# A change to a kernel

A Trainium2 kernel in raw Bass. Each change is traced through the code before it is run; then its result is given, and at the end why.

## The inputs

From the reference program:

~~~python
kernel_name = 'mk_seq_preln_d1_jaxref_r8_8e1583'
~~~

The reference program's inputs, by name, type and shape:

~~~text
L0_attn_x: float32 [16, 256, 128]
L0_attn_Wq: float32 [128, 128]
L0_attn_bq: float32 [128]
L0_attn_Wk: float32 [128, 128]
L0_attn_bk: float32 [128]
L0_attn_Wv: float32 [128, 128]
L0_attn_bv: float32 [128]
L0_attn_Wo: float32 [128, 128]
L0_attn_bo: float32 [128]
L0_ffn_Wg: float32 [128, 8]
L0_ffn_Ws1: float32 [128, 256]
L0_ffn_Ws3: float32 [128, 256]
L0_ffn_Ws2: float32 [256, 128]
L0_ffn_We1: float32 [8, 128, 256]
L0_ffn_We3: float32 [8, 128, 256]
L0_ffn_We2: float32 [8, 256, 128]
~~~

## The kernel

This version passes the check below. Parts that the changes do not touch are left out, as marked.

~~~python
from contextlib import ExitStack
import concourse.bass as bass
from concourse import mybir
ALU = mybir.AluOpType
ACT = mybir.ActivationFunctionType
AX = mybir.AxisListType
F32 = mybir.dt.float32
F32R = mybir.dt.float32r
P = 128
NB = 16
S = 256
D = 128
H = 16
DH = 8
G = 4
J = 4
TT = S // P
NT = NB * TT
F = 256
FH = F // P
NE = 8
NEX = NE + 1
CH = 512
NCH = NB * S // CH
CT = CH // P
KA = 96
KB = 104
NBUF = 3
SCALE = float(DH) ** -0.5
EPS = 1e-5
C_ROPE = 0
C_IDENT = C_ROPE + 2 * S
C_MASK = C_IDENT + P
C_ALL = C_MASK + J
def layer_kernel(nc, x, w_att, b_cols, bv, bo, Wg, w_up, w_down, const, out):
    with ExitStack() as ctx:
        def sb(name, shape, dt=F32):
            return ctx.enter_context(nc.sbuf_tensor(name, shape, dt))
        def sem(name):
            return ctx.enter_context(nc.semaphore(name))
        X = sb("X", [P, NT, D])
        cst = sb("cst", [P, C_ALL])
        wraw = sb("wraw", [P, 6, D])
# ... lines 44 to 46 left out
        stat = sb("stat", [P, TT, 6])
        mv = sb("mv", [P, TT, 2])
        veps = sb("veps", [P, TT])
        rstd = sb("rstd", [P, TT])
        halves = sb("halves", [P, TT])
        stat2 = sb("stat2", [P, TT, 6])
        mv2 = sb("mv2", [P, TT, 2])
        veps2 = sb("veps2", [P, TT])
        rstd2 = sb("rstd2", [P, TT])
        xn = sb("xn", [P, TT, D])
        xn2 = sb("xn2", [P, TT, D])
# ... lines 58 to 60 left out
        HL = sb("HL", [P, 2, 2, S], F32R)
        QK = sb("QK", [P, NBUF, 2, G, S], F32R)
        KZ = sb("KZ", [P, NBUF, G, J, S], F32R)
        VX = sb("VX", [P, NBUF, TT, H, 32])
        MX = sb("MX", [P, TT, H])
        MHL = sb("MHL", [P, TT, G, 2, J], F32R)
        MT = sb("MT", [32, S], F32R)
        PR = sb("PR", [P, 8, TT, S])
        UT = sb("UT", [P, G, S])
# ... lines 70 to 73 left out
        XH = sb("XH", [P, NB * S], F32R)
        XL = sb("XL", [P, NB * S], F32R)
        GE = sb("GE", [P, NT, NE])
        WHL = sb("WHL", [P, NT, 2, NE], F32R)
        WC = sb("WC", [P, CT, 2 * NE])
# ... lines 79 to 82 left out
        UPW, DNW = NEX * 2 * F, NEX * FH * D
# ... lines 84 to 87 left out
        SEL = qk_flat[0:2 * NE, 2 * DNW:2 * DNW + NE * P].rearrange("p (e m) -> p e m", e=NE)
        WT = qk_flat[0:2 * NE, 2 * DNW + NE * P:2 * DNW + NE * P + CH]
# ... lines 90 to 93 left out
        def rtile(n, width=NE):
            return vx_flat[:, n * NT * NE:n * NT * NE + NT * width].rearrange("p (t e) -> p t e", t=NT)
        gate, rank, wsel, wpart = rtile(0), rtile(1), rtile(2), rtile(3)
        beats = vx_flat[:, 4 * NT * NE:12 * NT * NE].rearrange("p (t e j) -> p t e j", t=NT, e=NE)
        wsum, wrec = GE[:, :, 0:1], GE[:, :, 1:2]
        ps = ctx.enter_context(nc.psum_tensor("ps", [P, 8, 512], F32))
        SA, SB, PU, PM = 0, 2, 5, 6
        ld = sem("ld")
        wld = sem("wld")
        xld = sem("xld")
        setup_dve = sem("setup_dve")
        setup_pool = sem("setup_pool")
        ve1 = sem("ve1"); ve2 = sem("ve2"); st1 = sem("st1"); mv1 = sem("mv1"); rs1 = sem("rs1")
        st2 = sem("st2"); mvs2 = sem("mvs2"); rs2 = sem("rs2")
        xn_ok = sem("xn_ok")
        xn2_ok = sem("xn2_ok")
        xt_ok = sem("xt_ok")
        xnT_ok = sem("xnT_ok")
# ... lines 112 to 114 left out
        bo_ok = sem("bo_ok")
# ... lines 116 to 119 left out
        mx_ok = sem("mx_ok")
        mh_ok = sem("mh_ok"); ml_ok = sem("ml_ok")
        mt_ok = sem("mt_ok")
# ... lines 123 to 133 left out
        wo_ok = sem("wo_ok")
        x2_ok = sem("x2_ok")
        xt2_ok = sem("xt2_ok"); xf_ok = sem("xf_ok"); xh_ok = sem("xh_ok"); xl_ok = sem("xl_ok")
# ... lines 137 to 150 left out
        HV = NEX * FH
        G0, U0, Y0, M0 = 0, 2, 4, 5
        rope = cst[:, C_ROPE:C_ROPE + 2 * S].rearrange("p (a t) -> p a t", a=2)
        ident = cst[:, C_IDENT:C_IDENT + P]
        def mask(j):
            return cst[:, C_MASK + j:C_MASK + j + 1]
        x_v = x.rearrange("b (a p) d -> p (b a) d", p=P)
        out_v = out.rearrange("b (a p) d -> p (b a) d", p=P)
        XLOADS = 4
        per_load = NT // XLOADS
        NLD = 6
        STACKS = 3 * G
        def wrow_bank(e):
            return M0 + (e % 2 if e < 3 else (e + 1) % 2)
        def tiles(b):
            return bass.ds(b * TT, TT)
        def stages(i):
            return (0 <= i + 2 < NB, 0 <= i + 1 < NB, 0 <= i < NB, 0 <= i - 1 < NB, 0 <= i - 2 < NB)
        def run(eng, iteration):
            first = NBUF - 1
            turns = (NB - 3 - first) // NBUF
            for i in range(-2, first):
                iteration(i, i % NBUF, stages(i), i)
            with eng.Fori(first, first + (turns - 1) * NBUF + 1, NBUF) as base:
                for r in range(NBUF):
                    iteration(base + r, (first + r) % NBUF, (True,) * 5, first)
            for i in range(first + turns * NBUF, NB + 2):
                iteration(i, i % NBUF, stages(i), i)
        block = ctx.enter_context(nc.Block())
        @block.sync
        def _(sp):
            for n in range(XLOADS):
                part = slice(n * per_load, (n + 1) * per_load)
                sp.dma_start(X[:, part, :], x_v[:, part, :]).then_inc(xld, 16)
            sp.dma_start(wraw[:, :, :], w_att.rearrange("p (n d) -> p n d", n=6)).then_inc(ld, 16)
            sp.dma_start(cst[:, :], const).then_inc(ld, 16)
            sp.dma_start(wg[:, :], Wg).then_inc(ld, 16)
            sp.dma_start(bcol[:, :], b_cols).then_inc(ld, 16)
            for n, b in enumerate((bv, bo)):
                sp.dma_start(brow[:, n, :], b.rearrange("(o d) -> o d", o=1).broadcast_to([P, D])).then_inc(ld, 16)
            sp.dma_start(up_raw[:, :, :], w_up).then_inc(wld, 16)
            sp.dma_start(dn_raw[:, :, :, :], w_down).then_inc(wld, 16)
            def iteration(i, ph, has, _):
                front, _, scores, _, _ = has
                if scores:
                    sp.wait_ge(mts_ok, i + 1)
                    for g in range(G):
                        sp.dma_start(QK[KA:KB, ph, 0, g, :].bitcast(F32), MT[8 * g:8 * g + 8, :].bitcast(F32)).then_inc(sh_ok, 16)
                if front:
                    f, pf = i + 2, (ph + 2) % NBUF
                    sp.wait_ge(lo_ok, f + 1)
                    flat = HL[:, :, :, :].rearrange("p a b t -> p (a b) t")
                    for r, (q, k) in enumerate(((0, 2), (1, 2), (0, 3))):
                        for g in range(G):
                            sp.dma_start(QK[32 * r:32 * r + 32, pf, :, g, :].bitcast(F32),
                                         flat[32 * g:32 * g + 32, q:k + 1:k - q, :].bitcast(F32)).then_inc(qk_ok, 16)
            run(sp, iteration)
            def store(c):
                sp.wait_ge(y_ok, c + 1)
                sp.dma_start(out_v[:, bass.ds(c * CT, CT), :], X[:, bass.ds(c * CT, CT), :]).then_inc(out_ok, 16)
            with sp.Fori(0, NCH, 1) as c:
                store(c)
            sp.wait_ge(out_ok, 16 * NCH)
        @block.gpsimd
        def _(pool):
            pool.memset(VX[:, :, :, :, :], 0.0).then_inc(setup_pool, 1)
            pool.wait_ge(setup_pool, 1)
            pool.memset(VX[:, :, :, :, DH:DH + 1], 1.0).then_inc(setup_pool, 1)
            pool.wait_ge(ld, 16 * NLD)
            pool.wait_ge(setup_dve, NBUF + 1)
            def root(b, v, r, ready, done):
                pool.wait_ge(ready, b + 1)
                pool.tensor_tensor(r[:, :], v[:, :], halves[:, :], op=ALU.pow).then_inc(done, 1)
            root(0, veps, rstd, ve1, rs1)
            def iteration(i, ph, has, _):
                front, _, _, _, gates = has
                if gates:
                    root(i - 2, veps2, rstd2, ve2, rs2)
                if front:
                    f, pf = i + 2, (ph + 2) % NBUF
                    pool.wait_ge(xn_ok, f + 1)
                    pool.tensor_tensor(X[:, tiles(f), :], X[:, tiles(f), :],
                                       brow[:, 1:2, :].broadcast_to([P, TT, D]), op=ALU.add).then_inc(bo_ok, 1)
                    pool.wait_ge(rk_ok, f + 1)
                    pool.wait_ge(rq_ok, f + 1)
                    pool.tensor_tensor(rc[:, :, :], rc[:, :, :], rs[:, :, :], op=ALU.add).then_inc(rot_ok, 1)
                    pool.wait_ge(hi_ok, f + 1)
                    pool.tensor_tensor(HL[:, :, 1, :], rc[:, :, :], HL[:, :, 0, :].bitcast(F32),
                                       op=ALU.subtract).then_inc(lo_ok, 1)
                if gates:
                    t = i - 2
                    pool.wait_ge(xh_ok, t + 1)
                    tok = bass.ds(t * S, S)
                    pool.tensor_tensor(XL[:, tok], xf[:, :], XH[:, tok].bitcast(F32),
                                       op=ALU.subtract).then_inc(xl_ok, 1)
                if front:
                    pool.wait_ge(qk_ok, 16 * STACKS * (f + 1))
                    if not isinstance(i, int) or i + 3 < NB:
                        root(i + 3, veps, rstd, ve1, rs1)
                    for j in range(J):
                        last = pool.tensor_scalar(KZ[:, pf, :, j, :], QK[:, pf, 1, :, :].bitcast(F32),
                                                  mask(j), 1.0, ALU.mult, ALU.mult)
                    last.then_inc(kz_ok, 1)
            run(pool, iteration)
            pool.wait_ge(sb_ok, NB * H)
            for e in range(NEX):
                pool.wait_ge(wh_ok, e + 1)
                pool.tensor_tensor(w_up_part[1][:, e, :], up_raw[:, e, :], w_up_part[0][:, e, :].bitcast(F32),
                                   op=ALU.subtract)
                pool.tensor_tensor(w_dn_part[1][:, e, :, :], dn_raw[:, e, :, :],
                                   w_dn_part[0][:, e, :, :].bitcast(F32), op=ALU.subtract).then_inc(wl_ok, 1)
            def chunk(c):
                for q in range(FH, HV):
                    e = q // FH
                    pool.wait_ge(h_ok, c * HV + q - 1)
                    pool.wait_ge(wb_ok, c * NE + e)
                    pool.wait_ge(si_ok, c * HV + q + 1)
                    pool.tensor_tensor(silw[:, q % 2, :], silu[:, q % 2, :], wrow[:, (e - 1) % 2, :],
                                       op=ALU.mult).then_inc(sw_ok, 1)
            chunk(0)
            with pool.Fori(1, NCH, 1) as c:
                chunk(c)
        @block.scalar
        def _(act):
            def evac_heads(b, half):
                act.wait_ge(pv_ok, b * G + 2 * half + 2)
                if half == 0 and (not isinstance(b, int) or b >= 1):
                    act.wait_ge(un_ok, b * TT)
                act.activation(UT[:, 2 * half:2 * half + 2, :], ps[:, PU, :].rearrange("p (g t) -> p g t", g=2),
                               ACT.Copy).then_inc(ut_ok, 1)
            def iteration(i, ph, has, _):
                front, _, scores, tail, gates = has
                if tail:
                    evac_heads(i - 1, 1)
                if front:
                    f = i + 2
                    act.wait_ge(xt_ok, f + 1)
                    if not isinstance(i, int) or f >= 1:
                        act.wait_ge(v_ok, f)
                    act.activation(xnT[:, :], ps[:, PM + 1, 0:S], ACT.Copy).then_inc(xnT_ok, 1)
                side = []
                def hi_part():
                    f = i + 2
                    act.wait_ge(rot_ok, f + 1)
                    if not isinstance(i, int) or f >= 1:
                        act.wait_ge(qk_ok, 16 * STACKS * f)
                    act.activation(HL[:, :, 0, :], rc[:, :, :], ACT.Copy).then_inc(hi_ok, 1)
                def second_norm():
                    t = i - 2
                    act.wait_ge(xt2_ok, t + 1)
                    if not isinstance(i, int) or t >= 1:
                        act.wait_ge(xl_ok, t)
                    act.activation(xf[:, :], ps[:, PM + 1, 0:S], ACT.Copy).then_inc(xf_ok, 1)
                    act.wait_ge(xf_ok, t + 1)
                    act.activation(XH[:, bass.ds(t * S, S)], xf[:, :], ACT.Copy).then_inc(xh_ok, 1)
                def gate_exp():
                    t = i - 2
                    act.wait_ge(g_ok, t + 1)
                    act.activation(GE[:, tiles(t), :], ps[:, PM, 0:TT * NE].rearrange("p (a e) -> p a e", a=TT),
                                   ACT.Exp, scale=-1.0).then_inc(ge_ok, 1)
                def att_evac():
                    t = i - 1
                    act.wait_ge(at_ok, t + 1)
                    act.activation(attT[:, :], ps[:, PM + 1, 0:S], ACT.Copy).then_inc(atT_ok, 1)
                after = {}
                if front:
                    after[4] = hi_part
                if gates:
                    after[5] = second_norm
                    after[7] = gate_exp
                if tail:
                    after[11] = att_evac
                for h in range(H):
                    if scores:
                        n = i * H + h
                        act.wait_ge(sb_ok, n + 1)
                        if h % G == 0 and (not isinstance(i, int) or H * i + h >= 8):
                            act.wait_ge(pv_ok, i * G + h // G - 1)
                        act.activation(PR[:, h % 8, :, :],
                                       ps[:, SB + (ph + h) % 3, :].rearrange("p (a t) -> p a t", a=TT),
                                       ACT.Exp, scale=SCALE).then_inc(ex_ok, 1)
                        if h == 9:
                            evac_heads(i, 0)
                    if h in after:
                        after[h]()
# ... lines 336 to 344 left out
            def hidden_hi(n, q):
                if not isinstance(n, int) or n >= 3:
                    act.wait_ge(dn_ok, n - 2)
                act.wait_ge(h_ok, n + 1)
                act.activation(hid_part[:, q % 3, 0, :], hid[:, q % 2, :], ACT.Copy).then_inc(hh_ok, 1)
            def sum_out(c):
                if not isinstance(c, int) or c >= 1:
                    act.wait_ge(y_t, c)
                act.wait_ge(dn_ok, c * HV + HV)
                act.activation(yT, ps[:, Y0, :], ACT.Copy).then_inc(yT_ok, 1)
# ... lines 355 to 374 left out
            with act.Fori(1, NCH, 1) as c:
                chunk(c)
            hidden_hi(NCH * HV - 1, HV - 1)
            sum_out(NCH - 1)
        @block.vector
        def _(dve):
            dve.wait_ge(ld, 16 * NLD)
            dve.memset(halves[:, :], -0.5).then_inc(setup_dve, 1)
            for n in range(NBUF):
                dve.memset(QK[KA:P, n, 1, :, :].bitcast(F32), 1.0).then_inc(setup_dve, 1)
            def norm_stats(src, st, s_st):
                for a in range(TT):
                    last = dve.bn_stats(st[:, a, :], src[:, a, :])
                last.then_inc(s_st, 1)
            def norm_mean(b, st, m, v, s_mv, done):
                for a in range(TT):
                    last = dve.bn_aggr(m[:, a, :], st[:, a, :])
                last.then_inc(s_mv, 1)
                dve.wait_ge(s_mv, b + 1)
                dve.tensor_scalar(v[:, :], m[:, :, 1:2].rearrange("p a o -> p (a o)"), EPS, None,
                                  ALU.add).then_inc(done, 1)
            def norm_apply(src, dst, b, m, r, s_rs, done):
                dve.wait_ge(s_rs, b + 1)
                for a in range(TT):
                    last = dve.tensor_scalar(dst[:, a, :], src[:, a, :], m[:, a, 0:1], r[:, a:a + 1],
                                             ALU.subtract, ALU.mult)
                last.then_inc(done, 1)
            def first_apply(f, static):
                if not static:
                    dve.wait_ge(xt_ok, f)
                norm_apply(X[:, tiles(f), :], xn, f, mv, rstd, rs1, xn_ok)
            dve.wait_ge(xld, 16 * XLOADS)
            norm_stats(X[:, tiles(0), :], stat, st1)
            dve.wait_ge(st1, 1)
            norm_mean(0, stat, mv, veps, mv1, ve1)
            first_apply(0, True)
            def iteration(i, ph, has, lowest):
                front, maxima, scores, tail, gates = has
                more = front and (not isinstance(i, int) or i + 3 < NB)
                def reduce(u):
                    if not maxima:
                        return
                    a = i + 1
                    dve.wait_ge(sa_ok, a * H + u + 1)
                    hp, qt = u // 2, u % 2
                    dve.tensor_reduce(MX[:, qt, 2 * hp:2 * hp + 2],
                                      ps[:, SA + u % 2, :].rearrange("p (h k) -> p h k", h=2),
                                      op=ALU.max, axis=AX.X).then_inc(mx_ok, 1)
                def rope_mul(n, wait, bank_, done):
                    f = i + 2
                    dve.wait_ge(wait, f + 1)
                    if n == 0 and (not isinstance(i, int) or f >= 1):
                        dve.wait_ge(lo_ok, f)
                    dve.scalar_tensor_tensor(rc[:, n, :], ps[:, PM + bank_, 0:S], bcol[:, 2 * n:2 * n + 1],
                                             rope[:, 0, :], op0=ALU.add, op1=ALU.mult)
                    dve.scalar_tensor_tensor(rs[:, n, :], ps[:, PM + bank_, S:2 * S], bcol[:, 2 * n + 1:2 * n + 2],
                                             rope[:, 1, :], op0=ALU.add, op1=ALU.mult).then_inc(done, 1)
                def values():
                    f, pf = i + 2, (ph + 2) % NBUF
                    dve.wait_ge(v_ok, f + 1)
                    if not isinstance(i, int) or i >= 1:
                        dve.wait_ge(pv_ok, i * G)
                    dve.tensor_tensor(VX[:, pf, :, :, 0:DH],
                                      ps[:, PM, 0:S].rearrange("p (a h d) -> p a h d", a=TT, h=H),
                                      brow[:, 0:1, :].rearrange("p o (h d) -> p o h d", h=H)
                                      .broadcast_to([P, TT, H, DH]), op=ALU.add).then_inc(vx_ok, 1)
                def normalise(a):
                    t = i - 1
                    bk_ = PM + 1 - a
                    u = ps[:, bk_, :].rearrange("p (h c) -> p h c", h=H)
                    dve.wait_ge(un_ok, t * TT + a + 1)
                    dve.reciprocal(rden[:, a, :], u[:, :, DH:DH + 1].rearrange("p h o -> p (h o)")).then_inc(rd_ok, 1)
                    dve.wait_ge(rd_ok, t * TT + a + 1)
                    if a == 0 and (not isinstance(i, int) or t >= 1):
                        dve.wait_ge(at_ok, t)
                    dve.tensor_tensor(att[:, a, :].rearrange("p (h d) -> p h d", h=H), u[:, :, 0:DH],
                                      rden[:, a, :].rearrange("p (h o) -> p h o", o=1).broadcast_to([P, H, DH]),
                                      op=ALU.mult).then_inc(att_ok, 1)
                if scores:
                    dve.wait_ge(mt_ok, i + 1)
                    if not isinstance(i, int) or i >= 1:
                        dve.wait_ge(sh_ok, 16 * G * i)
                    dve.tensor_copy(MT[:, :], ps[0:32, PM, 0:S]).then_inc(mts_ok, 1)
                reduce(0); reduce(1)
                if front:
                    rope_mul(0, q_ok, 0, rq_ok)
                reduce(2); reduce(3)
                if front:
                    rope_mul(1, k_ok, 1, rk_ok)
                if gates:
                    gt = i - 2
                    if not isinstance(i, int) or gt >= 1:
                        dve.wait_ge(xt2_ok, gt)
                    norm_apply(X[:, tiles(gt), :], xn2, gt, mv2, rstd2, rs2, xn2_ok)
                reduce(4); reduce(5)
                if front:
                    values()
                reduce(6); reduce(7)
                reduce(8)
                if more:
                    norm_stats(X[:, tiles(i + 3), :], stat, st1)
                if tail:
                    normalise(0)
                if more:
                    dve.wait_ge(st1, i + 4)
                reduce(9)
                if more:
                    norm_mean(i + 3, stat, mv, veps, mv1, ve1)
                if tail:
                    normalise(1)
                reduce(10); reduce(11)
                reduce(12); reduce(13)
                if tail:
                    t = i - 1
                    dve.wait_ge(wo_ok, t + 1)
                    dve.wait_ge(bo_ok, t + 1)
                    dve.tensor_tensor(X[:, tiles(t), :], ps[:, PM, 0:S].rearrange("p (a d) -> p a d", a=TT),
                                      X[:, tiles(t), :], op=ALU.add).then_inc(x2_ok, 1)
                    dve.wait_ge(x2_ok, t + 1)
                reduce(14)
                if tail:
                    norm_stats(X[:, tiles(i - 1), :], stat2, st2)
                    dve.wait_ge(st2, i)
                reduce(15)
                if tail:
                    norm_mean(i - 1, stat2, mv2, veps2, mvs2, ve2)
                if more:
                    first_apply(i + 3, False)
                if maxima:
                    a = i + 1
                    dve.wait_ge(mx_ok, a * H + H)
                    if not isinstance(i, int) or a >= 1:
                        dve.wait_ge(mt_ok, a)
                    m = MX[:, :, :].rearrange("p a (g j) -> p a g j", g=G)
                    dve.tensor_scalar(MHL[:, :, :, 0, :], m, -1.0, None, ALU.mult).then_inc(mh_ok, 1)
                    dve.wait_ge(mh_ok, a + 1)
                    for qt in range(TT):
                        last = dve.scalar_tensor_tensor(
                            MHL[:, qt, :, 1, :], m[:, qt, :, :], -1.0, MHL[:, qt, :, 0, :].bitcast(F32),
                            op0=ALU.mult, op1=ALU.subtract)
                    last.then_inc(ml_ok, 1)
            run(dve, iteration)
            steps = [0]
            def step(ins):
                steps[0] += 1
                ins.then_inc(rt, 1)
                dve.wait_ge(rt, steps[0])
            dve.wait_ge(sb_ok, NB * H)
            dve.wait_ge(kz_ok, NB)
            dve.tensor_tensor(SEL, ident[0:2 * NE, 0:NE].rearrange("p (e o) -> p e o", o=1)
                              .broadcast_to([2 * NE, NE, P]),
                              ident[0:2 * NE, NE:2 * NE].rearrange("p (e o) -> p e o", o=1)
                              .broadcast_to([2 * NE, NE, P]), op=ALU.add).then_inc(sel_ok, 1)
            dve.wait_ge(pv_ok, NB * G)
            dve.wait_ge(ge_ok, NB)
# ... lines 530 to 547 left out
            def hidden_lo(n, q):
                dve.wait_ge(hh_ok, n + 1)
                dve.tensor_tensor(hid_part[:, q % 3, 1, :], hid[:, q % 2, :], hid_part[:, q % 3, 0, :].bitcast(F32),
                                  op=ALU.subtract).then_inc(hl_ok, 1)
            def residual(c):
                dve.wait_ge(y_t, c + 1)
                rows = X[:, bass.ds(c * CT, CT), :]
                dve.tensor_tensor(rows, ps[:, M0 + 1, :].rearrange("p (a d) -> p a d", a=CT), rows,
                                  op=ALU.add).then_inc(y_ok, 1)
            def chunk(c):
                dyn = not isinstance(c, int)
# ... lines 559 to 562 left out
                for q in range(HV):
# ... lines 564 to 566 left out
                    if q < FH:
                        dve.wait_ge(si_ok, n + 1)
                        dve.scalar_tensor_tensor(hid[:, q % 2, :], silu[:, q % 2, :], 1.0 / 3.0, ps[:, U0 + q % 2, :],
                                                 op0=ALU.mult, op1=ALU.mult).then_inc(h_ok, 1)
                    else:
                        dve.wait_ge(sw_ok, c * NE * FH + q - FH + 1)
                        dve.tensor_tensor(hid[:, q % 2, :], silw[:, q % 2, :], ps[:, U0 + q % 2, :],
                                          op=ALU.mult).then_inc(h_ok, 1)
                    if q == 0:
                        if dyn or c >= 1:
# ... lines 577 to 587 left out
        def _(pe):
            mm = pe.matmul
            pe.wait_ge(ld, 16 * NLD)
            pe.wait_ge(setup_pool, 2)
            def heads_out(b, pb, g):
                dyn = not isinstance(b, int)
                pe.wait_ge(ex_ok, b * H + 4 * g + 4)
                if g == 0:
                    pe.wait_ge(vx_ok, b + 1)
                    if dyn or b >= 1:
                        pe.wait_ge(ut_ok, b * 2)
                if g == 2:
                    pe.wait_ge(ut_ok, b * 2 + 1)
                for kt in range(TT):
                    for j in range(J):
                        last = mm(ps[32 * j:32 * j + 32, PU, (g % 2) * S:(g % 2 + 1) * S],
                                  VX[:, pb, kt, G * g + j, :], PR[:, (G * g + j) % 8, kt, :],
                                  start=kt == 0, stop=kt == TT - 1)
                last.then_inc(pv_ok, 1)
            def iteration(i, ph, has, _):
# ... lines 608 to 610 left out
                pa = (ph + 1) % NBUF
                def unit(u):
                    if not maxima:
                        return
                    a = i + 1
                    if u == 0:
                        pe.wait_ge(kz_ok, a + 1)
                    n = a * H + u
                    if dyn or n >= 2:
                        pe.wait_ge(mx_ok, n - 1)
                    hp, qt = u // 2, u % 2
                    g, j = hp // 2, 2 * (hp % 2)
                    mm(ps[:, SA + u % 2, :], QK[0:KA, pa, 0, g, qt * P:(qt + 1) * P],
                       KZ[0:KA, pa, g, j:j + 2, :], start=True, stop=True).then_inc(sa_ok, 1)
                def head(h):
                    if not scores:
                        return
                    n = i * H + h
                    if h == 0:
                        pe.wait_ge(sh_ok, (i + 1) * (16 * G))
                    if dyn or n >= 3:
                        pe.wait_ge(ex_ok, n - 2)
                    g, j = h // J, h % J
                    for kt in range(TT):
                        last = mm(ps[:, SB + (ph + h) % 3, kt * S:(kt + 1) * S],
                                  KZ[0:KB, ph, g, j, kt * P:(kt + 1) * P], QK[0:KB, ph, 0, g, :],
                                  start=True, stop=True)
                    last.then_inc(sb_ok, 1)
                def project(n, bank_, done):
                    for s, w in enumerate((wraw[:, 2 * n, :], wraw[:, 2 * n + 1, :])):
                        last = mm(ps[:, PM + bank_, s * S:(s + 1) * S], w, xnT[:, :], start=True, stop=True)
                    last.then_inc(done, 1)
                def back_to_rows(a, bank_):
                    for g in range(G):
                        last = pe.transpose(ps[:, PM + bank_, g * P:(g + 1) * P], UT[:, g, a * P:(a + 1) * P], ident)
                    last.then_inc(un_ok, 1)
                if scores:
                    pe.wait_ge(ml_ok, i + 1)
                    if dyn or i >= 2:
                        pe.wait_ge(x2_ok, i - 1)
                    else:
                        pe.wait_ge(vx_ok, i + 2)
                    for a in range(TT):
                        last = pe.transpose(ps[0:32, PM, a * P:(a + 1) * P],
                                            MHL[:, a, :, :, :].rearrange("p g l j -> p (g l j)").bitcast(F32), ident)
                    last.then_inc(mt_ok, 1)
                if tail:
                    heads_out(t, (ph - 1) % NBUF, 3)
                if front:
                    pe.wait_ge(xn_ok, f + 1)
                    if dyn or i >= 2:
                        pe.wait_ge(atT_ok, i - 1)
                    elif i >= -1:
                        pe.wait_ge(rk_ok, f)
                    for a in range(TT):
                        last = pe.transpose(ps[:, PM + 1, a * P:(a + 1) * P], xn[:, a, :], ident)
                    last.then_inc(xt_ok, 1)
                unit(0); unit(1)
                if front:
                    pe.wait_ge(xnT_ok, f + 1)
                    if scores:
                        pe.wait_ge(mts_ok, i + 1)
                    elif i == -1:
                        pe.wait_ge(vx_ok, f)
                    project(0, 0, q_ok)
                unit(2); unit(3)
                head(0)
                if front:
                    project(1, 1, k_ok)
                head(1)
                unit(4); unit(5)
                head(2)
                if front:
                    pe.wait_ge(rq_ok, f + 1)
                    for a in range(TT):
                        last = mm(ps[:, PM, a * P:(a + 1) * P], xnT[:, a * P:(a + 1) * P], wraw[:, 4, :],
                                  start=True, stop=True)
                    last.then_inc(v_ok, 1)
                head(3); head(4)
                unit(6); unit(7)
                if gates:
                    pe.wait_ge(xn2_ok, gt + 1)
                    if front:
                        pe.wait_ge(rk_ok, f + 1)
                    else:
                        pe.wait_ge(atT_ok, i - 1)
                    for a in range(TT):
                        last = pe.transpose(ps[:, PM + 1, a * P:(a + 1) * P], xn2[:, a, :], ident)
                    last.then_inc(xt2_ok, 1)
                head(5)
                if scores:
                    heads_out(i, ph, 0)
                head(6)
                if gates:
                    pe.wait_ge(xf_ok, gt + 1)
                    if front:
                        pe.wait_ge(vx_ok, f + 1)
                    elif scores:
                        pe.wait_ge(mts_ok, i + 1)
                    else:
                        pe.wait_ge(x2_ok, i - 1)
                    for a in range(TT):
                        last = mm(ps[:, PM, a * NE:(a + 1) * NE], xf[:, a * P:(a + 1) * P], wg[:, :],
                                  start=True, stop=True)
                    last.then_inc(g_ok, 1)
                head(7)
                unit(8)
                if tail:
                    pe.wait_ge(ut_ok, t * 2 + 2)
                    if gates:
                        pe.wait_ge(xf_ok, gt + 1)
                    elif front:
                        pe.wait_ge(rk_ok, f + 1)
                    back_to_rows(0, 1)
                head(8)
                unit(9)
                if tail:
                    if gates:
                        pe.wait_ge(ge_ok, gt + 1)
                    elif front:
                        pe.wait_ge(vx_ok, f + 1)
                    back_to_rows(1, 0)
                head(9)
                if scores:
                    heads_out(i, ph, 1)
                unit(10); unit(11)
                head(10); head(11)
                if tail:
                    pe.wait_ge(att_ok, t * TT + TT)
                    for a in range(TT):
                        last = pe.transpose(ps[:, PM + 1, a * P:(a + 1) * P], att[:, a, :], ident)
                    last.then_inc(at_ok, 1)
                unit(12); unit(13)
                head(12); head(13)
                if scores:
                    heads_out(i, ph, 2)
                if tail:
                    pe.wait_ge(atT_ok, t + 1)
                    for a in range(TT):
                        last = mm(ps[:, PM, a * P:(a + 1) * P], attT[:, a * P:(a + 1) * P], wraw[:, 5, :],
                                  start=True, stop=True)
                    last.then_inc(wo_ok, 1)
                unit(14); unit(15)
                head(14); head(15)
            run(pe, iteration)
            pe.wait_ge(sel_ok, 1)
            pe.wait_ge(xl_ok, NB)
            pe.wait_ge(ge_ok, NB)
            pe.wait_ge(ut_ok, NB * 2)
            def up(c, q):
                dyn = not isinstance(c, int)
                n = c * HV + q
                e, v = q // FH, q % FH
# ... lines 764 to 773 left out
            def down(c, q):
                e, v = q // FH, q % FH
                if q == 0 and (not isinstance(c, int) or c >= 1):
                    pe.wait_ge(yT_ok, c)
                pe.wait_ge(hl_ok, c * HV + q + 1)
                for k, (l, m) in enumerate(((0, 0), (0, 1), (1, 0))):
                    last = mm(ps[:, Y0, :], w_dn_part[l][:, e, v, :], hid_part[:, q % 3, m, :],
                              start=q == 0 and k == 0, stop=q == HV - 1 and k == 2)
                last.then_inc(dn_ok, 1)
            def sum_rows(c):
                pe.wait_ge(yT_ok, c + 1)
                for a in range(CT):
                    last = pe.transpose(ps[:, M0 + 1, a * P:(a + 1) * P], yT[:, a * P:(a + 1) * P], ident)
                last.then_inc(y_t, 1)
# ... lines 788 to 841 left out
def kernel(L0_attn_x, L0_attn_Wq, L0_attn_bq, L0_attn_Wk, L0_attn_bk, L0_attn_Wv, L0_attn_bv, L0_attn_Wo, L0_attn_bo,
# ... lines 843 to 846 left out
    def swapped(a):
        a = np.asarray(a)
        return a.reshape(a.shape[:-1] + (a.shape[-1] // 2, 2))[..., ::-1].reshape(a.shape)
    w_att = np.concatenate([np.asarray(L0_attn_Wq), swapped(L0_attn_Wq), np.asarray(L0_attn_Wk),
                            swapped(L0_attn_Wk), np.asarray(L0_attn_Wv), np.asarray(L0_attn_Wo)], axis=1)
# ... lines 852 to 859 left out
    for name, a in (("x", L0_attn_x), ("w_att", w_att), ("b_cols", b_cols), ("bv", L0_attn_bv), ("bo", L0_attn_bo),
# ... lines 861 to 863 left out
        args.append(nc.dram_tensor(f"in_{name}", a.shape, mybir.dt.from_np(a.dtype), kind="ExternalInput").ap())
    args.append(nc.dram_tensor("out_0", (NB, S, D), F32, kind="ExternalOutput").ap())
# ... lines 866 to 869 left out
~~~

## The check

Each version is built for the chip and then run in the instruction-level simulator with its race detector on. The run must end, and the outputs must be finite and agree with the reference within bounds. A version can fail by a data race, a semaphore race, a deadlock, NaN or inf, wrong values, a read of memory that it has not written, or a refusal by the build. The simulator fills memory that was never written with NaN and refuses most reads of bytes that still belong to an earlier tile.

## Change 1, to the kernel above

~~~diff
--- before.py
+++ after.py
@@ -100,7 +100,7 @@
         SA, SB, PU, PM = 0, 2, 5, 6
         ld = sem("ld")
         wld = sem("wld")
-        xld = sem("xld")
+        xld = [sem(f"xld{n}") for n in range(4)]
         setup_dve = sem("setup_dve")
         setup_pool = sem("setup_pool")
         ve1 = sem("ve1"); ve2 = sem("ve2"); st1 = sem("st1"); mv1 = sem("mv1"); rs1 = sem("rs1")
@@ -156,8 +156,7 @@
             return cst[:, C_MASK + j:C_MASK + j + 1]
         x_v = x.rearrange("b (a p) d -> p (b a) d", p=P)
         out_v = out.rearrange("b (a p) d -> p (b a) d", p=P)
-        XLOADS = 4
-        per_load = NT // XLOADS
+        XLOADS = (0, 2, 4, 16, NT)
         NLD = 6
         STACKS = 3 * G
         def wrow_bank(e):
@@ -179,11 +178,11 @@
         block = ctx.enter_context(nc.Block())
         @block.sync
         def _(sp):
-            for n in range(XLOADS):
-                part = slice(n * per_load, (n + 1) * per_load)
-                sp.dma_start(X[:, part, :], x_v[:, part, :]).then_inc(xld, 16)
-            sp.dma_start(wraw[:, :, :], w_att.rearrange("p (n d) -> p n d", n=6)).then_inc(ld, 16)
-            sp.dma_start(cst[:, :], const).then_inc(ld, 16)
+            for n, (lo, hi) in enumerate(zip(XLOADS, XLOADS[1:])):
+                sp.dma_start(X[:, lo:hi, :], x_v[:, lo:hi, :]).then_inc(xld[n], 16)
+                if n == 0:
+                    sp.dma_start(cst[:, :], const).then_inc(ld, 16)
+                    sp.dma_start(wraw[:, :, :], w_att.rearrange("p (n d) -> p n d", n=6)).then_inc(ld, 16)
             sp.dma_start(wg[:, :], Wg).then_inc(ld, 16)
             sp.dma_start(bcol[:, :], b_cols).then_inc(ld, 16)
             for n, b in enumerate((bv, bo)):
@@ -216,12 +215,12 @@
             pool.memset(VX[:, :, :, :, :], 0.0).then_inc(setup_pool, 1)
             pool.wait_ge(setup_pool, 1)
             pool.memset(VX[:, :, :, :, DH:DH + 1], 1.0).then_inc(setup_pool, 1)
-            pool.wait_ge(ld, 16 * NLD)
             pool.wait_ge(setup_dve, NBUF + 1)
             def root(b, v, r, ready, done):
                 pool.wait_ge(ready, b + 1)
                 pool.tensor_tensor(r[:, :], v[:, :], halves[:, :], op=ALU.pow).then_inc(done, 1)
             root(0, veps, rstd, ve1, rs1)
+            pool.wait_ge(ld, 16 * NLD)
             def iteration(i, ph, has, _):
                 front, _, _, _, gates = has
                 if gates:
@@ -314,9 +313,9 @@
                     act.activation(attT[:, :], ps[:, PM + 1, 0:S], ACT.Copy).then_inc(atT_ok, 1)
                 after = {}
                 if front:
-                    after[4] = hi_part
+                    after[2] = hi_part
                 if gates:
-                    after[5] = second_norm
+                    after[3] = second_norm
                     after[7] = gate_exp
                 if tail:
                     after[11] = att_evac
@@ -378,7 +377,6 @@
             sum_out(NCH - 1)
         @block.vector
         def _(dve):
-            dve.wait_ge(ld, 16 * NLD)
             dve.memset(halves[:, :], -0.5).then_inc(setup_dve, 1)
             for n in range(NBUF):
                 dve.memset(QK[KA:P, n, 1, :, :].bitcast(F32), 1.0).then_inc(setup_dve, 1)
@@ -403,11 +401,12 @@
                 if not static:
                     dve.wait_ge(xt_ok, f)
                 norm_apply(X[:, tiles(f), :], xn, f, mv, rstd, rs1, xn_ok)
-            dve.wait_ge(xld, 16 * XLOADS)
+            dve.wait_ge(xld[0], 16)
             norm_stats(X[:, tiles(0), :], stat, st1)
             dve.wait_ge(st1, 1)
             norm_mean(0, stat, mv, veps, mv1, ve1)
             first_apply(0, True)
+            dve.wait_ge(ld, 16 * NLD)
             def iteration(i, ph, has, lowest):
                 front, maxima, scores, tail, gates = has
                 more = front and (not isinstance(i, int) or i + 3 < NB)
@@ -450,69 +449,83 @@
                     dve.tensor_tensor(att[:, a, :].rearrange("p (h d) -> p h d", h=H), u[:, :, 0:DH],
                                       rden[:, a, :].rearrange("p (h o) -> p h o", o=1).broadcast_to([P, H, DH]),
                                       op=ALU.mult).then_inc(att_ok, 1)
+                def second_apply():
+                    if not gates:
+                        return
+                    gt = i - 2
+                    if not isinstance(i, int) or gt >= 1:
+                        dve.wait_ge(xt2_ok, gt)
+                    norm_apply(X[:, tiles(gt), :], xn2, gt, mv2, rstd2, rs2, xn2_ok)
+                def residual():
+                    t = i - 1
+                    dve.wait_ge(wo_ok, t + 1)
+                    dve.wait_ge(bo_ok, t + 1)
+                    dve.tensor_tensor(X[:, tiles(t), :], ps[:, PM, 0:S].rearrange("p (a d) -> p a d", a=TT),
+                                      X[:, tiles(t), :], op=ALU.add).then_inc(x2_ok, 1)
+                def split_maxima():
+                    a = i + 1
+                    if tail:
+                        dve.wait_ge(x2_ok, i)
+                    if maxima:
+                        dve.wait_ge(mx_ok, a * H + H)
+                        if not isinstance(i, int) or a >= 1:
+                            dve.wait_ge(mt_ok, a)
+                        m = MX[:, :, :].rearrange("p a (g j) -> p a g j", g=G)
+                        dve.tensor_scalar(MHL[:, :, :, 0, :], m, -1.0, None, ALU.mult).then_inc(mh_ok, 1)
+                        dve.wait_ge(mh_ok, a + 1)
+                        for qt in range(TT):
+                            last = dve.scalar_tensor_tensor(
+                                MHL[:, qt, :, 1, :], m[:, qt, :, :], -1.0, MHL[:, qt, :, 0, :].bitcast(F32),
+                                op0=ALU.mult, op1=ALU.subtract)
+                        last.then_inc(ml_ok, 1)
+                if gates:
+                    dve.wait_ge(st2, i - 1)
                 if scores:
                     dve.wait_ge(mt_ok, i + 1)
                     if not isinstance(i, int) or i >= 1:
                         dve.wait_ge(sh_ok, 16 * G * i)
                     dve.tensor_copy(MT[:, :], ps[0:32, PM, 0:S]).then_inc(mts_ok, 1)
+                if gates:
+                    norm_mean(i - 2, stat2, mv2, veps2, mvs2, ve2)
                 reduce(0); reduce(1)
+                second_apply()
+                reduce(2)
                 if front:
                     rope_mul(0, q_ok, 0, rq_ok)
-                reduce(2); reduce(3)
+                reduce(3)
                 if front:
                     rope_mul(1, k_ok, 1, rk_ok)
-                if gates:
-                    gt = i - 2
-                    if not isinstance(i, int) or gt >= 1:
-                        dve.wait_ge(xt2_ok, gt)
-                    norm_apply(X[:, tiles(gt), :], xn2, gt, mv2, rstd2, rs2, xn2_ok)
-                reduce(4); reduce(5)
+                reduce(4)
                 if front:
                     values()
-                reduce(6); reduce(7)
+                reduce(5)
+                if more:
+                    if isinstance(i, int) and i < 0:
+                        for n in ((1,) if i == -2 else (2, 3)):
+                            dve.wait_ge(xld[n], 16)
+                    norm_stats(X[:, tiles(i + 3), :], stat, st1)
+                    dve.wait_ge(st1, i + 4)
+                reduce(6)
+                if more:
+                    norm_mean(i + 3, stat, mv, veps, mv1, ve1)
+                reduce(7)
                 reduce(8)
-                if more:
-                    norm_stats(X[:, tiles(i + 3), :], stat, st1)
                 if tail:
                     normalise(0)
-                if more:
-                    dve.wait_ge(st1, i + 4)
                 reduce(9)
-                if more:
-                    norm_mean(i + 3, stat, mv, veps, mv1, ve1)
                 if tail:
                     normalise(1)
-                reduce(10); reduce(11)
+                reduce(10)
+                reduce(11)
+                if more:
+                    first_apply(i + 3, False)
                 reduce(12); reduce(13)
                 if tail:
-                    t = i - 1
-                    dve.wait_ge(wo_ok, t + 1)
-                    dve.wait_ge(bo_ok, t + 1)
-                    dve.tensor_tensor(X[:, tiles(t), :], ps[:, PM, 0:S].rearrange("p (a d) -> p a d", a=TT),
-                                      X[:, tiles(t), :], op=ALU.add).then_inc(x2_ok, 1)
-                    dve.wait_ge(x2_ok, t + 1)
-                reduce(14)
+                    residual()
+                reduce(14); reduce(15)
+                split_maxima()
                 if tail:
                     norm_stats(X[:, tiles(i - 1), :], stat2, st2)
-                    dve.wait_ge(st2, i)
-                reduce(15)
-                if tail:
-                    norm_mean(i - 1, stat2, mv2, veps2, mvs2, ve2)
-                if more:
-                    first_apply(i + 3, False)
-                if maxima:
-                    a = i + 1
-                    dve.wait_ge(mx_ok, a * H + H)
-                    if not isinstance(i, int) or a >= 1:
-                        dve.wait_ge(mt_ok, a)
-                    m = MX[:, :, :].rearrange("p a (g j) -> p a g j", g=G)
-                    dve.tensor_scalar(MHL[:, :, :, 0, :], m, -1.0, None, ALU.mult).then_inc(mh_ok, 1)
-                    dve.wait_ge(mh_ok, a + 1)
-                    for qt in range(TT):
-                        last = dve.scalar_tensor_tensor(
-                            MHL[:, qt, :, 1, :], m[:, qt, :, :], -1.0, MHL[:, qt, :, 0, :].bitcast(F32),
-                            op0=ALU.mult, op1=ALU.subtract)
-                    last.then_inc(ml_ok, 1)
             run(dve, iteration)
             steps = [0]
             def step(ins):
@@ -644,7 +657,9 @@
                     for g in range(G):
                         last = pe.transpose(ps[:, PM + bank_, g * P:(g + 1) * P], UT[:, g, a * P:(a + 1) * P], ident)
                     last.then_inc(un_ok, 1)
-                if scores:
+                def maxima_rows():
+                    if not scores:
+                        return
                     pe.wait_ge(ml_ok, i + 1)
                     if dyn or i >= 2:
                         pe.wait_ge(x2_ok, i - 1)
@@ -654,9 +669,9 @@
                         last = pe.transpose(ps[0:32, PM, a * P:(a + 1) * P],
                                             MHL[:, a, :, :, :].rearrange("p g l j -> p (g l j)").bitcast(F32), ident)
                     last.then_inc(mt_ok, 1)
-                if tail:
-                    heads_out(t, (ph - 1) % NBUF, 3)
-                if front:
+                def front_tokens():
+                    if not front:
+                        return
                     pe.wait_ge(xn_ok, f + 1)
                     if dyn or i >= 2:
                         pe.wait_ge(atT_ok, i - 1)
@@ -665,30 +680,29 @@
                     for a in range(TT):
                         last = pe.transpose(ps[:, PM + 1, a * P:(a + 1) * P], xn[:, a, :], ident)
                     last.then_inc(xt_ok, 1)
-                unit(0); unit(1)
-                if front:
+                def queries():
+                    if not front:
+                        return
                     pe.wait_ge(xnT_ok, f + 1)
                     if scores:
                         pe.wait_ge(mts_ok, i + 1)
                     elif i == -1:
                         pe.wait_ge(vx_ok, f)
                     project(0, 0, q_ok)
-                unit(2); unit(3)
-                head(0)
-                if front:
-                    project(1, 1, k_ok)
-                head(1)
-                unit(4); unit(5)
-                head(2)
-                if front:
+                def keys():
+                    if front:
+                        project(1, 1, k_ok)
+                def values():
+                    if not front:
+                        return
                     pe.wait_ge(rq_ok, f + 1)
                     for a in range(TT):
                         last = mm(ps[:, PM, a * P:(a + 1) * P], xnT[:, a * P:(a + 1) * P], wraw[:, 4, :],
                                   start=True, stop=True)
                     last.then_inc(v_ok, 1)
-                head(3); head(4)
-                unit(6); unit(7)
-                if gates:
+                def second_tokens():
+                    if not gates:
+                        return
                     pe.wait_ge(xn2_ok, gt + 1)
                     if front:
                         pe.wait_ge(rk_ok, f + 1)
@@ -697,11 +711,9 @@
                     for a in range(TT):
                         last = pe.transpose(ps[:, PM + 1, a * P:(a + 1) * P], xn2[:, a, :], ident)
                     last.then_inc(xt2_ok, 1)
-                head(5)
-                if scores:
-                    heads_out(i, ph, 0)
-                head(6)
-                if gates:
+                def gate_logits():
+                    if not gates:
+                        return
                     pe.wait_ge(xf_ok, gt + 1)
                     if front:
                         pe.wait_ge(vx_ok, f + 1)
@@ -713,45 +725,60 @@
                         last = mm(ps[:, PM, a * NE:(a + 1) * NE], xf[:, a * P:(a + 1) * P], wg[:, :],
                                   start=True, stop=True)
                     last.then_inc(g_ok, 1)
-                head(7)
-                unit(8)
-                if tail:
+                def rows_0():
+                    if not tail:
+                        return
                     pe.wait_ge(ut_ok, t * 2 + 2)
                     if gates:
                         pe.wait_ge(xf_ok, gt + 1)
                     elif front:
                         pe.wait_ge(rk_ok, f + 1)
                     back_to_rows(0, 1)
-                head(8)
-                unit(9)
-                if tail:
+                def rows_1():
+                    if not tail:
+                        return
                     if gates:
                         pe.wait_ge(ge_ok, gt + 1)
                     elif front:
                         pe.wait_ge(vx_ok, f + 1)
                     back_to_rows(1, 0)
-                head(9)
-                if scores:
-                    heads_out(i, ph, 1)
-                unit(10); unit(11)
-                head(10); head(11)
-                if tail:
+                def attention_T():
+                    if not tail:
+                        return
                     pe.wait_ge(att_ok, t * TT + TT)
                     for a in range(TT):
                         last = pe.transpose(ps[:, PM + 1, a * P:(a + 1) * P], att[:, a, :], ident)
                     last.then_inc(at_ok, 1)
-                unit(12); unit(13)
-                head(12); head(13)
-                if scores:
-                    heads_out(i, ph, 2)
-                if tail:
+                def output():
+                    if not tail:
+                        return
                     pe.wait_ge(atT_ok, t + 1)
                     for a in range(TT):
                         last = mm(ps[:, PM, a * P:(a + 1) * P], attT[:, a * P:(a + 1) * P], wraw[:, 5, :],
                                   start=True, stop=True)
                     last.then_inc(wo_ok, 1)
-                unit(14); unit(15)
-                head(14); head(15)
+                def heads(g):
+                    if scores:
+                        heads_out(i, ph, g)
+                maxima_rows()
+                unit(0)
+                if tail:
+                    heads_out(t, (ph - 1) % NBUF, 3)
+                unit(1); front_tokens()
+                unit(2); queries()
+                unit(3); keys()
+                unit(4); head(0); head(1); values()
+                unit(5); head(2); head(3)
+                unit(6); second_tokens(); head(4); head(5)
+                unit(7); heads(0); head(6)
+                unit(8); gate_logits(); head(7); rows_0()
+                unit(9); head(8); head(9); rows_1()
+                unit(10); heads(1)
+                unit(11); head(10); head(11); attention_T()
+                unit(12); head(12); output()
+                unit(13); heads(2)
+                unit(14); head(13)
+                unit(15); head(14); head(15)
             run(pe, iteration)
             pe.wait_ge(sel_ok, 1)
             pe.wait_ge(xl_ok, NB)
~~~

### Trace

1. Hunks in order.
 - `xld` becomes four semaphores.
 - `XLOADS` becomes bounds (0, 2, 4, 16, 32), so X arrives in four loads of 2, 2, 12 and 16 tiles, with `cst` and `wraw` issued after the first.
 - Pool's `ld` wait moves after `root(0,...)`.
 - ACT's `hi_part` and `second_norm` move to heads 2 and 3.
 - DVE's `ld` wait moves after `first_apply(0, True)`, and the first `norm_stats` now waits `xld[0]`.
 - DVE's iteration is reordered: `second_apply`, the first norm, `residual`, `split_maxima`; `norm_mean` of stat2 slides into the next iteration.
 - PE's parts become functions in a new order among units and heads (banks 0-7).

2. Do the loads cover every read of X? Block 0 is tiles 0-1, behind `xld[0]`. At i=-2, `norm_stats(X[:, tiles(1)])` reads tiles 2-3 after `xld[1]`. At i=-1 the waits are `xld[2]` and `xld[3]`, and the read is tiles 4-5 inside load 4:16. Every later block follows those waits in DVE order. Pool's add of `brow` waits `xn_ok` f+1, which follows the DVE read. Each semaphore carries one DMA and is awaited at its full 16, the only value that the Trainium skill's DMA page accepts as landed.

3. What did the early `ld` waits protect? Between old and new position DVE touches `halves`, QK rows 96-127, X, stat, mv, veps, rstd and xn. None is loaded under `ld`. Pool's `root(0)` reads veps (`ve1`) and halves (`setup_dve` >= 4, from 1+3 increments). First uses of `brow`, `mask`, `bcol` and `rope` still come after `ld`. The count stays 6: cst, wraw, wg, bcol and two brow loads, so 96 is met.

4. Second norm across iterations. At the end of iteration i, `norm_stats(X[:, tiles(i - 1), :], stat2, st2)` follows `split_maxima`, which does `if tail: dve.wait_ge(x2_ok, i)`. Residual t=i-1 raises `x2_ok` to i, so the same-engine read of X waits for its writer. Next iteration's `dve.wait_ge(st2, i - 1)` wants block i-2's count: for i=2, 1; for i=17, 16. Block 15 is counted at i=16. Both match.
 Then `norm_mean(i - 2)` writes mv2 and veps2. Earlier readers include `second_apply(i-3)` on DVE and Pool's root of i-3; that apply waited `rs2`, so Pool's root is past, and `dve.wait_ge(st2, i - 1)`, whose increment is on a later DVE instruction than the apply, shows the apply past too. Does Pool now stall at `root(i - 2, veps2,...)`? It waits `ve2` >= i-1, which needs DVE past the MT copy, hence `mt_ok` from PE's first part of iteration i, plus `sh_ok` of i-1. Neither needs Pool's iteration i.

5. First norm. `norm_stats(i+3)` follows reduce(5), `norm_mean` follows reduce(6), and `first_apply` follows reduce(11). `st1` >= i+4 sits between stats and aggregate; `mv1` is awaited in `norm_mean`; `rs1` and `xt_ok` >= i+3 in the apply. xn's previous reader is `front_tokens` of f=i+2 in this iteration, so `xt_ok` orders it.
 Could the `rs1` wait before reduce(12) deadlock? Pool gives `root(i+3)` after lo, xl and `qk_ok`. These need `rq_ok` and `rk_ok` (DVE, before reduce 4), ACT's hi after head 2, ACT's XH after head 3, and SP's copies. PE emits head 3 after unit 5 and `xt2_ok` after unit 6, which needs only reduce(4). No path needs reduce(12).

6. DVE and PE by hand at i=5 (f=7, t=4, gt=3). PE issues mt, unit 0 (`kz_ok` 7, from Pool iteration 4), heads_out(4, g=3), unit 1, front tokens (`xn_ok` 8, from DVE iteration 4; `atT_ok` 4), then unit 2 (`mx_ok` 97, reduce 0) and queries. DVE meets reduce 0 and 1, `second_apply` (`rs2` 4, Pool's first step; `xt2_ok` 3), reduce 2, q rope, reduce 3, k rope. Unit 4 needs reduce 2; `values` on PE needs `rq_ok` 8, already on the way. DVE's values need `v_ok` 8, issued before unit 5, and `pv_ok` 20, given by heads_out(4, 3).
 Then `second_tokens` needs `xn2_ok` 4 and `rk_ok` 8. heads(0) at unit 7 needs four exps, `vx_ok` 6 and `ut_ok` 10; ACT's half-1 evacuation of block 4 opened its iteration. No cycle in this half.

7. The second half. `gate_logits` waits `xf_ok` 4 and `vx_ok` 8; rows_0 follows head 7; rows_1 waits `ge_ok` 4, from ACT after head 7. DVE's normalise(0) sits before reduce(9), and rows_0 is issued before unit 9; normalise(1) sits before reduce(10), and rows_1 before unit 10. ACT at head 9 waits `pv_ok` 22 (heads(1), unit 10) and `un_ok` 10 (rows_1); does PE need ACT beyond head 9 first? heads(1) needs exp 7, head 10 exp 7, head 11 exp 8. It does not.
 ACT's exp 8 waits `pv_ok` 21 and exp 12 waits 22; heads(0) precedes head 8 and heads(1) precedes head 12. attention_T follows head 11, att_evac comes after exp 11, output follows head 12, and residual's `wo_ok` is issued before unit 14. heads(2) needs exp 11 and `ut_ok` 11, from the evacuation at head 9. Head 15 needs exp 12. The chain finishes.

8. PSUM banks 6 and 7, which the Trainium skill forbids two engines to share in one quadrant at once. Bank 6: mt is read before `mts_ok`, awaited by queries; q before `rq_ok`, awaited by values; v before `vx_ok`, awaited by logits; logits before `ge_ok`, awaited by rows_1; rows_1 before `att_ok` 10, awaited before output; output before `x2_ok`, awaited by the next mt.
 Bank 7: xn rows to `xnT_ok`, k to `rk_ok`, xn2 rows to `xf_ok`, rows_0 to `att_ok`, att rows to `atT_ok`, awaited by the next front tokens. Bank 5: g=2 waits the half-0 evacuation, g=0 the half-1 evacuation; moving g=3 behind unit 0 alters neither. Banks 0-1 keep the `mx_ok` distance of two, banks 2-4 the `ex_ok` distance of three.

9. Ring slots. Are QK and KZ slot ph-1 free when block i+2 is written? SP waits `mts_ok` i+1 before issuing, which follows PE's mt of iteration i, issued after head(15) of i-1. Matmuls complete in program order by the TensorE page, so the old reads are over. Pool's KZ write follows `qk_ok`. VX is guarded by `pv_ok` i*G.

10. Edges. i=-2: no reduces; PE runs block 0's front; DVE does ropes, values and block 1's norm; Pool's root(1) follows `qk_ok` 192. i=-1: units for block 0 need `kz_ok` 1; front tokens wait `rk_ok` 1; `split_maxima` skips `mt_ok`. i=0 and 1: mt waits `vx_ok` 2 and 3. i=1: rows_0 takes the `rk_ok` branch and rows_1 the `vx_ok` branch. The loop covers i=2 to 10. i=13: `more` is false on DVE, and Pool's test i+3<NB agrees. i=14, 15: no front; logits wait `mts_ok`. i=16: logits wait `x2_ok` 15. i=17: only gates; st2=16 holds, and logits wait `x2_ok` 16.

11. Names and hand-over. The nested `residual` and `values` are local to `iteration`; the later `residual(c)` stays separate. f, t and gt on PE come from lines left out (608-610), used as before. ACT's tail (336-344) and most of the aliases (79-93) are left out too. PE still enters the second phase on `xl_ok`, `ge_ok` and `ut_ok`, and `ge_ok` 16 follows the last residual through stat2, xn2, xf and the logits.

12. Weighing. No ordering, count or cycle fault appears. The riskiest new access is the `stat2` read carried into the next iteration, closed by `dve.wait_ge(st2, i - 1)`; the likeliest stall, `first_apply` before reduce(12), has every producer upstream of unit 7. The forecast is a pass.

Verdict before the run: it passes the check (chance of passing: 90 in 100).

### Result

The version passed the check.

## Why change 1 passed

A near version failed with a semaphore race:

~~~text
SemaphoreRace: DVE (I-1918) waits for semaphore $102 xld >= 16, which can be met by SP (I-52) (incremented it to 16) and also by SP (I-57) (incremented it to 64): on hardware the wait may pass after either.
~~~

From that version to this one:

~~~diff
--- before.py
+++ after.py
@@ -101,5 +101,5 @@
         ld = sem("ld")
         wld = sem("wld")
-        xld = sem("xld")
+        xld = [sem(f"xld{n}") for n in range(4)]
         setup_dve = sem("setup_dve")
         setup_pool = sem("setup_pool")
@@ -180,5 +180,5 @@
         def _(sp):
             for n, (lo, hi) in enumerate(zip(XLOADS, XLOADS[1:])):
-                sp.dma_start(X[:, lo:hi, :], x_v[:, lo:hi, :]).then_inc(xld, 16)
+                sp.dma_start(X[:, lo:hi, :], x_v[:, lo:hi, :]).then_inc(xld[n], 16)
                 if n == 0:
                     sp.dma_start(cst[:, :], const).then_inc(ld, 16)
@@ -402,5 +402,5 @@
                     dve.wait_ge(xt_ok, f)
                 norm_apply(X[:, tiles(f), :], xn, f, mv, rstd, rs1, xn_ok)
-            dve.wait_ge(xld, 16)
+            dve.wait_ge(xld[0], 16)
             norm_stats(X[:, tiles(0), :], stat, st1)
             dve.wait_ge(st1, 1)
@@ -502,5 +502,6 @@
                 if more:
                     if isinstance(i, int) and i < 0:
-                        dve.wait_ge(xld, 32 if i == -2 else 16 * (len(XLOADS) - 1))
+                        for n in ((1,) if i == -2 else (2, 3)):
+                            dve.wait_ge(xld[n], 16)
                     norm_stats(X[:, tiles(i + 3), :], stat, st1)
                     dve.wait_ge(st1, i + 4)
~~~

The change lets DVE start on block 0 before the rest of X has landed. The easiest break is the partial wait that this needs.

The near version kept one `xld` for all four X loads and waited `xld >= 16` for the first. The message says this wait can be met by I-52, which raised `xld` to 16, and also by I-57, which raised it to 64. Four increments of 16 make 64, so I-57 is likely the last X load.

The rule is in the Trainium skill's DMA page, and the message agrees. A DMA's 16 is a sum over engines that finish independently, so with several DMAs in flight on one semaphore, early completions of later loads can fill the count before the first has landed. DVE could then read tiles 0-1 too early. The near version's `32` at `i == -2` is partial in the same way, though the message names only 16.

Here `.then_inc(xld[n], 16)` gives each load its own semaphore. `dve.wait_ge(xld[0], 16)` then means load 0:2 alone, `xld[1]` means 2:4, and `xld[2]` and `xld[3]` come before the read of tiles 4-5. The starting kernel shared one `xld` safely because it waited for `16 * XLOADS`, the whole 64.

On a chip. No chip run of this version is shown, and a pass in the simulator leaves that open.

The trace in hindsight. The forecast was right. Step 2 decided it: each semaphore carries one DMA and is awaited at its full 16, which is the very difference from the near version.

Step 12 named the carried `stat2` read as the riskiest access. That was sound and closed, but the near run broke at the X loads, which step 2 had already closed.

Step 11 left the PE names of lines 608-610, ACT's tail and most of the aliases unseen; the result settles those for the checker. The pass also settles the stall doubt over `first_apply` before `reduce(12)` in the simulator.

To carry over. When one wait for all of several DMA loads is split into earlier partial waits, check that no wait for part of a shared semaphore's total stands in for one particular load, unless each increment that it does not count is ordered after the wait or after the increments that it counts; a semaphore per load, awaited at its full 16, closes it.
